# Group-normalised row-weighted column attention with a residual

A Trainium2 kernel in raw Bass, and a series of changes to it. Each change is traced through the code, then its result is given.

The kernel group-normalises `x`, derives a softmax weight per row by scoring every row against row 0, attends across the columns and adds the result to `x`. Each engine runs its own program inside one `nc.Block()`, and order between engines comes only from semaphores that instructions and DMAs increment. The setup loads weights, masks and six chunks of `x`, finds the largest weight magnitudes, and gathers statistics into `ST`. A loop over 24 chunks then transposes `X` through hand-assigned banks of `PS`, scales and shifts it into three rotating `XN` buffers, splits it into fp16 highs and lows, and computes the scores in banks 6 and 7. On the vector engine `step` waits on `s_dve` until the instruction inside it has completed, so that a later one on the same engine can read its result.

## The inputs

The reference program's inputs, by name, type and shape:

~~~text
x: float32 [1, 128, 192, 192]
L0_conv_Wq: float32 [192, 192]
L0_conv_Wk: float32 [192, 192]
L0_conv_Wv: float32 [192, 192]
L0_conv_Wq_s: float32 [192, 192]
L0_conv_Wk_s: float32 [192, 192]
L0_conv_res_mask: int32 [1, 192]
L0_conv_seq_mask: int32 [1, 128]
~~~

## The kernel

This version passes the check below. Parts that the changes do not touch are left out, as marked.

~~~python
import concourse.bass as bass
from concourse import mybir
from contextlib import ExitStack
fp32 = mybir.dt.float32
fp16 = mybir.dt.float16
int32 = mybir.dt.int32
ALU = mybir.AluOpType
ACT = mybir.ActivationFunctionType
AX = mybir.AxisListType
R, C, E, H = 128, 192, 192, 12
D = E // H
G, GC = 32, E // 32
P = 128
E1 = E - P
HALF = H // 2
EH = HALF * D
FMAX = 3.4028234663852886e38
EPS = 1e-5
U_SCALE = 0.125
SW_SCALE = 2.0
CI = 8
SI = (2, 4)
NXT = (2, 4)
CW = (2 * EH + E, 2 * EH)
RI = 16
NRC = R // RI
NV = 5
NCH = C // CI
XC = 32
NXC = C // XC
WQ, WK, WV, WQS, WKS = range(5)
def row_column_attention(nc, x, wq, wk, wv, wqs, wks, res_mask, seq_mask, out):
    xs = x.rearrange("b r c e -> (b r) c e")
    outs = out.rearrange("b r c e -> (b r) c e")
    xt_dram = nc.dram_tensor("xt_scratch", [NCH // 2, P, 6 * CI * R], fp16, kind="Internal").ap()
    v0_dram = nc.dram_tensor("v0_scratch", [P, R, 2 * E], fp16, kind="Internal").ap()
    v1_dram = nc.dram_tensor("v1_scratch", [2, E1, R, E], fp16, kind="Internal").ap()
    ctx = ExitStack()
    with ctx:
        def sb(name, shape, dt=fp32):
            return ctx.enter_context(nc.sbuf_tensor(name, shape, dt))
        def sem(name):
            return ctx.enter_context(nc.semaphore(name))
        BIG = sb("BIG", [P, C * E])
        X = BIG[:, :]
        AR = C * E // 2
        QA = BIG[:, 0:AR].bitcast(fp16).rearrange("p (m s) -> p m s", s=2 * C)
        KA = BIG[:, AR:2 * AR].bitcast(fp16).rearrange("p (m s) -> p m s", s=2 * C)
        TT = [BIG[:, c * CI * E:(c + 1) * CI * E].bitcast(fp16).rearrange("p (s t n) -> p t s n", t=3, s=2)
              for c in range(NCH)]
        VN = 3 * RI * E // 2
# ... lines 52 to 55 left out
        XO = [BIG[:, AR + 2 * k * RI * E:AR + 2 * (k + 1) * RI * E].rearrange("p (t r e) -> p t r e", t=2, e=E)
              for k in range(3)]
        EXTRA = sb("EXTRA", [P, 10496])
        place = [0]
        def part(n):
            place[0] += n
            return EXTRA[:, place[0] - n:place[0]]
        UH0, UL0, UH1, UL1 = (part(C * H // 2).bitcast(fp16) for _ in range(4))
        after_u = place[0]
        XN = [part(CI * E).rearrange("p (t n) -> p t n", t=3) for _ in range(3)]
        place[0] = after_u
        ST = part(G * NXC * 6).rearrange("p (g c s) -> p g c s", g=G, c=NXC)
        X0 = part(2 * E).rearrange("p (t n) -> p t n", t=2)
        AB = part(2 * 256).rearrange("p (t n) -> p t n", t=2)
        row_i = part(C).bitcast(int32)
        DM = part(G * 2 * NXC).rearrange("p (g k) -> p g k", g=G)
        place[0] = after_u + 3 * CI * E
        WKT = part(2 * 256).rearrange("p (t n) -> p t n", t=2)
        QM = part(4 * C).rearrange("p (t a n) -> p t a n", t=2, a=2)
        place[0] = 0
        XT = [part(3 * CI * R // 2).bitcast(fp16) for _ in range(4)]
        VS = [q.rearrange("p (i s) -> p i s", s=2 * E) for q in XT[2:4]]
        at_first = place[0]
        FLAT = part(C * H)
        at_tq = place[0]
        TQ = [part(4 * EH) for _ in range(4)]
        TQ = [[q[:, 0:SI[h] * EH].rearrange("p (m i) -> p m i", i=SI[h]) for q in TQ] for h in range(2)]
        AT = [EXTRA[:, o:o + HALF * 2 * C].bitcast(fp16).rearrange("p (h t n) -> p h t n", h=HALF, t=2)
              for o in (at_first, 0)]
        place[0] = at_tq
        LG = [part(2 * 256).rearrange("p (t n) -> p t n", t=2) for _ in range(2)]
        LLOW = [part(C) for _ in range(2)]
        V0 = V0 + [EXTRA[:, HALF * 2 * C:HALF * 2 * C + RI * E].bitcast(fp16)
                   .rearrange("p (r s e) -> p r s e", s=2, e=E)]
        OLOW = [EXTRA[:, at_tq + k * 512:at_tq + (k + 1) * 512] for k in range(3)]
        SW = sb("SW", [P, C * H])
        V1 = V1 + [SW[:, 0:RI * E // 2].bitcast(fp16).rearrange("p (r e) -> p r e", e=E)]
        W = SW[:, 0:5 * 2 * E].rearrange("p (w t n) -> p w t n", w=5, t=2)
        QX = SW[:, 5 * 2 * E:6 * 2 * E].rearrange("p (t n) -> p t n", t=2)
        WP = sb("WP", [P, 2, 2, sum(CW)], fp16)
        ident = sb("ident", [P, P])
        ones = sb("ones", [P, P])
        M01 = sb("M01", [P, 2, C])
        NEG = sb("NEG", [P, 2, C])
        small = sb("small", [P, 512])
        sp = [0]
        def col(n):
            sp[0] += n
            return small[:, sp[0] - n:sp[0]]
# ... lines 105 to 107 left out
        res01 = col(2)
        parity = col(2)
        mx5, m5t, mxb, rv5, d5 = col(5), col(1), col(5), col(5), col(5)
        alpha = col(1)
        s1, mean, s2, s3, var, y, t_n, y2 = (col(G) for _ in range(8))
        abc = col(6)
        smx, ssum, sinv = col(18), col(18), col(18)
        lmx, lsum, linv = col(2), col(2), col(2)
        row01 = M01[:, 1, :]
        PS = ctx.enter_context(nc.psum_tensor("PS", [P, 8, 512], fp32))
        GS = PS[:, 6, 2 * C:2 * C + 2 * G].rearrange("p (a g) -> p a g", a=2)
        s_x = [sem(f"x_loaded{c}") for c in range(NXC)]
        s_params = sem("params_loaded")
        STORES = 16 * 7
        s_wld = sem("weights_loaded")
        N_WEIGHTS = 5 * 3
        N_PARAMS = 2 + 4
        s_zero = sem("tiles_zeroed")
        s_const = sem("constants_ready")
        s_dve = sem("vector_step")
        s_wmax = sem("weight_max_ready")
        s_wmaxT = sem("weight_max_transposed")
        s_wd = sem("weight_max_diagonal")
        s_wb = sem("weight_max_everywhere")
        s_rv = sem("weight_scales_ready")
        s_wsc = sem("weights_scaled")
        s_wh = sem("weight_highs_ready")
        s_wl = sem("weight_lows_ready")
        s_wkt = sem("wks_and_x0_transposed")
        s_wkr = sem("wks_transposed_read")
        s_st1 = sem("row_means_summed")
        s_mm1 = sem("means_added")
        s_st2 = sem("squares_summed")
        s_mm2 = sem("squares_added")
        s_var = sem("variance_ready")
        s_std = sem("deviation_ready")
        s_ab = sem("scale_shift_rows")
        s_abT = sem("scale_shift_columns_psum")
        s_x0n = sem("x0_normalised")
        s_qs = sem("row_queries_psum")
        s_qm = sem("row_queries_masked")
        s_u = sem("score_vectors_psum")
        s_uh = sem("score_vector_highs")
        s_ul = sem("score_vectors_split")
        s_tr = sem("x_transposed")
        s_xn = sem("xnT_ready")
        s_h = sem("xnT_highs")
        s_l = sem("xnT_lows")
        s_sp = sem("xnT_stored")
        s_xc = sem("xnT_odd_tile_ready")
        s_ld = sem("xnT_even_tile_lows")
        s_sc = sem("scores_psum")
# ... lines 160 to 189 left out
        s_out = [sem(f"out_stored{k}") for k in range(3)]
        def when(eng, s, value):
            if not isinstance(value, int) or value > 0:
                eng.wait_ge(s, value)
        NG = [C // n for n in SI]
        SPT = [NXT[h] * CI // SI[h] for h in range(2)]
        TURNS = [NCH // n for n in NXT]
        def projected(h, g):
            ps = PS[:, 2 * (g % 4):2 * (g % 4) + 2, :]
            return ps if h == 0 else ps.rearrange("p a (b n) -> p (a b) n", b=2)
        REGIONS = [[(0, P // (n * CI), C + E1), (P // (n * CI), TURNS[h], E1)] for h, n in enumerate(NXT)]
        def u_out(eng, pu, k, high):
            for rows, dst_h, dst_l, n, src in (
                    (slice(0, P), UH0, UL0, H, lambda q: q[:, :, 0:C]),
                    (slice(0, E1), UH1, UL1, 2 * H, lambda q: q[:, :, C:2 * C:2]),
                    (slice(E1, P), UH1, UL1, 2 * H, lambda q: q[:, :, C + 1:2 * C:2])):
                off = 2 * k + (H if rows.start else 0)
                s = src(pu[rows]).rearrange("p h i -> p i h")
                dh = dst_h[rows].rearrange("p (i s) -> p i s", s=n)[:, :, off:off + 2]
                dl = dst_l[rows].rearrange("p (i s) -> p i s", s=n)[:, :, off:off + 2]
                if high:
                    ins = eng.activation(dh, s, ACT.Copy, scale=U_SCALE)
                else:
                    ins = eng.scalar_tensor_tensor(dl, s, U_SCALE, dh, ALU.mult, ALU.subtract)
            return ins
        W_PARTS = ((0, WQ, 0, EH), (EH, WK, 0, EH), (2 * EH, WV, 0, E),
                   (CW[0], WQ, EH, EH), (CW[0] + EH, WK, EH, EH))
        U_AT = [2, 3, 4, 5, 6, 7]
        scored_at, scored = {c: [] for c in range(NCH)}, 0
        for c in range(U_AT[-1] + 1, NCH):
            if 2 * scored + 2 <= c - 3:
                scored_at[c].append(scored)
                scored += 1
        scored_at[NCH] = list(range(scored, NCH // 2))
        PARTS = 3
        BLOCKS = C * H // P // PARTS
        PAIRS = NCH // 2 // PARTS
        def part_psum(p):
            return PS[:, 2 * p:2 * p + 2, :].rearrange("p a b -> p (a b)")[:, 0:BLOCKS * P]
        BUF = [4, 0, 1, 2, 3]
        BPC = H
        block = ctx.enter_context(nc.Block())
        @block.sync
        def _(sp):
            for c in range(NXC):
                if c == 1:
                    sp.wait_ge(s_wld, 16 * N_WEIGHTS)
                sp.dma_start(X[:, c * XC * E:(c + 1) * XC * E],
                             xs[:, c * XC:(c + 1) * XC, :].rearrange("r c e -> r (c e)")).then_inc(s_x[c], 16)
            for c in range(0, NCH, 2):
                sp.wait_ge(s_l, c + 2)
                sp.wait_ge(s_ld, c + 2)
                full = xt_dram[c // 2, :, 0:4 * CI * R].rearrange("p (c a n) -> p c a n", a=2, n=512)
# ... lines 243 to 249 left out
                for s in range(2):
                    to = rest[s * E1:(s + 1) * E1]
                    sp.dma_start(to[:, :, 0, :], mixed[0:E1, s::2, :]).then_inc(s_sp, 16)
                    sp.dma_start(to[:, :, 1, :], odd[E1:P, s::2, :]).then_inc(s_sp, 16)
            sp.wait_ge(s_sc, NCH // 2)
            sp.wait_ge(s_sp, STORES * NCH // 2)
            def load_xt(h, pair, odd, b):
                src = xt_dram[bass.ds(pair, 1), :, :].rearrange("a p n -> p (a n)")
                n0, n1 = 2 * CI * R, 4 * CI * R
                sp.dma_start(XT[b][:, 0:n0], src[:, odd * n0:(odd + 1) * n0]).then_inc(s_xt[h][b], 16)
                sp.dma_start(XT[b][:, n0:], src[:, n1 + odd * CI * R:n1 + (odd + 1) * CI * R]
                             ).then_inc(s_xt[h][b], 16)
            def store_v(c, b, second):
                for k in range(2):
                    if not second:
                        cols = slice(k * CI // 2, (k + 1) * CI // 2)
                        sp.dma_start(v0_dram[bass.ds(c * CI + k * CI // 2, CI // 2), :, :]
                                     .rearrange("i r s -> r i s"), VS[b][:, cols, :]).then_inc(s_vs[b], 16)
                    else:
                        sp.dma_start(v1_dram[k, bass.ds(c * CI - P, CI), :, :].rearrange("i r s -> r i s"),
                                     VS[b][:, :, k * E:(k + 1) * E]).then_inc(s_vs[b], 16)
            def first(t, b, second):
                c = 2 * t + b
                sp.wait_ge(s_pj[0], (c - 1) * (CI // SI[0]))
                load_xt(0, t, b, b)
                sp.wait_ge(s_kvl[0], (c - 1) * (CI // SI[0]))
                store_v(c - 2, b, second)
# ... lines 277 to 282 left out
            for b in range(2):
                sp.wait_ge(s_kvl[0], (NCH - 1 + b) * (CI // SI[0]))
                store_v(NCH - 2 + b, b, True)
            for b in range(4):
                if b == 2:
                    for k in range(2):
                        sp.wait_ge(s_vs[k], 32 * (NCH // 2))
                load_xt(1, b // 2, b % 2, b)
            with sp.Fori(1, TURNS[1]) as t:
# ... lines 292 to 294 left out
            def load_v(n, parts=(0, 1)):
                k, r0 = BUF[n % NV], n * RI
                to = (V0[k], V1[k])
                of = (v0_dram[:, r0:r0 + RI, :].rearrange("j r (s e) -> j r s e", s=2),
                      v1_dram[:, :, r0:r0 + RI, :].rearrange("s j r e -> (s j) r e"))
                for t in parts:
                    sp.dma_start(to[t], of[t]).then_inc(s_vl[n % NV], 16)
            def load_x(n, parts=(0, 1)):
                k, rows = n % 3, slice(n * RI, (n + 1) * RI)
                to = (XO[k][:, 0, :, :], XO[k][0:E1, 1, :, :])
                of = (xs[rows, 0:P, :].rearrange("r i e -> i r e"), xs[rows, P:C, :].rearrange("r i e -> i r e"))
                for t in parts:
                    sp.dma_start(to[t], of[t]).then_inc(s_xl[k], 16)
# ... lines 308 to 336 left out
        def _(pool):
            pool.memset(ident[:, :], 0.0).then_inc(s_zero, 1)
            pool.memset(ones[:, :], 1.0).then_inc(s_const, 1)
            pool.memset(UH1.bitcast(fp32), 0.0).then_inc(s_const, 1)
            pool.memset(UL1.bitcast(fp32), 0.0).then_inc(s_const, 1)
            pool.memset(res_i[:, :], 1).then_inc(s_zero, 1)
            pool.wait_ge(s_zero, 2)
            pool.affine_select(out=ident[:, :], in_=ident[:, :], compare_op=ALU.not_equal, fill=1.0,
                               base=0, pattern=[[-1, P]], channel_multiplier=1).then_inc(s_const, 1)
            pool.wait_ge(s_wh, 1)
            for col0, w, w0, n in W_PARTS:
                pool.tensor_tensor(WP[:, 1, :, col0:col0 + n], W[:, w, :, w0:w0 + n],
                                   WP[:, 0, :, col0:col0 + n], ALU.subtract).then_inc(s_wl, 1)
            for c in range(NCH):
                pool.wait_ge(s_h, c + 1)
                pool.tensor_tensor(TT[c][:, 1:3, 1, :], XN[c % 3][:, 1:3, :], TT[c][:, 1:3, 0, :],
                                   ALU.subtract).then_inc(s_l, 1)
            for h in range(2):
                for t0, t1, low in REGIONS[h]:
                    with pool.Fori(t0, t1) as t:
                        for g in range(SPT[h]):
                            n = SPT[h] * t + g
                            pool.wait_ge(s_qh[h], n + 1)
                            pool.tensor_tensor(QA[:, :, bass.ds(SI[h] * n + low, SI[h])], TQ[h][g % 4],
                                               QA[:, :, bass.ds(SI[h] * n, SI[h])],
                                               ALU.subtract).then_inc(s_ql[h], 1)
            for n in range(NRC):
                for hp in range(HALF):
                    m = n * HALF + hp
                    pool.wait_ge(s_ol, m + 1)
                    pool.wait_ge(s_ad, 2 * m + 2)
                    o = XO[n % 3][0:E1, 1, :, hp * 2 * D:(hp + 1) * 2 * D]
                    pool.tensor_tensor(o, o, OLOW[m % 3][0:E1, :].rearrange("p (r e) -> p r e", r=RI),
                                       ALU.add).then_inc(s_lo, 1)
        @block.scalar
        def _(act):
            for k, w in enumerate((wq, wk, wv, wqs, wks)):
                act.dma_start(W[:, k, 0, :], w[0:P, :]).then_inc(s_wld, 16)
                act.dma_start(W[0:E1, k, 1, :], w[P:E, :]).then_inc(s_wld, 16)
                act.dma_start(W[E1:P, k, 1, :], w[P:E, :]).then_inc(s_wld, 16)
            act.dma_start(X0[:, 0, :], xs[0, 0:P, :]).then_inc(s_params, 16)
            act.dma_start(X0[0:E1, 1, :], xs[0, P:C, :]).then_inc(s_params, 16)
            act.dma_start(seq_i[:, :], seq_mask.rearrange("a r -> r a")).then_inc(s_params, 16)
            act.wait_ge(s_zero, 2)
            act.dma_start(res_i[:, 0:1], res_mask[:, 0:P].rearrange("a r -> r a")).then_inc(s_params, 16)
            act.dma_start(res_i[0:E1, 1:2], res_mask[:, P:C].rearrange("a r -> r a")).then_inc(s_params, 16)
            act.dma_start(row_i, res_mask.partition_broadcast(P).rearrange("p a r -> p (a r)")
                          ).then_inc(s_params, 16)
            act.wait_ge(s_rv, 1)
            for k in range(5):
# ... lines 387 to 392 left out
            act.wait_ge(s_var, 1)
            nc.scalar.activation(t_n, var, ACT.Sqrt).then_inc(s_std, 1)
            def xn_high(c):
                act.wait_ge(s_xn, c + 1)
                act.wait_ge(s_xc, c + 1)
                nc.scalar.copy(TT[c][:, :, 0, :], XN[c % 3]).then_inc(s_h, 1)
            act.wait_ge(s_const, 4)
            act.wait_ge(s_x0n, 1)
            for c in range(NCH):
                act.wait_ge(s_tr, c + 1)
                when(act, s_l, c - 2)
                when(act, s_ld, c - 2)
                nc.scalar.activation(XN[c % 3][:, 2, :], PS[:, 3 * (c % 2) + 2, :], ACT.Identity,
                                     bias=abc[:, 5:6], scale=abc[:, 2:3]).then_inc(s_xc, 1)
                if c:
                    xn_high(c - 1)
                if c in U_AT:
                    k = U_AT.index(c)
                    act.wait_ge(s_u, k + 1)
                    u_out(nc.scalar, PS[:, 6:8, :], k, True).then_inc(s_uh, 1)
            xn_high(NCH - 1)
            for p in range(PARTS):
                act.wait_ge(s_ssh, p + 1)
                fp = FLAT[:, p * BLOCKS * R:(p + 1) * BLOCKS * R]
                nc.scalar.activation(fp, fp, ACT.Exp).then_inc(s_sex, 1)
            for p in range(PARTS):
                act.wait_ge(s_swt, p + 1)
                nc.scalar.copy(SW[:, p * BLOCKS * P:(p + 1) * BLOCKS * P], part_psum(p)).then_inc(s_sw, 1)
            for h in range(2):
                def q_high(n, g):
                    act.wait_ge(s_tq[h], n + 1)
                    nc.scalar.copy(QA[:, :, bass.ds(SI[h] * n, SI[h])], TQ[h][g % 4]).then_inc(s_qh[h], 1)
                def body(t):
                    for g in range(SPT[h]):
                        n = SPT[h] * t + g
                        ps = projected(h, g)
                        b, at = divmod(g * SI[h], CI)
                        act.wait_ge(s_pj[h], n + 1)
                        if h == 0:
                            if at == 0:
                                when(act, s_vs[b], 32 * t)
                            nc.scalar.copy(VS[b][:, at:at + SI[h], 0:E],
                                           ps[:, :, 2 * EH:2 * EH + E]).then_inc(s_kvh[h], 1)
                        nc.scalar.copy(KA[:, :, bass.ds(SI[h] * n, SI[h])],
# ... lines 437 to 443 left out
                def attention_high(k):
                    act.wait_ge(s_att[h], k + 1)
                    nc.scalar.copy(AT[h][:, k, :, 0:C],
                                   PS[:, 4 + k % 2, 0:2 * C].rearrange("p (t n) -> p t n", t=2)
                                   ).then_inc(s_ath[h], 1)
                for k in range(HALF):
                    act.wait_ge(s_qk[h], k + 1)
                    when(act, s_lr[h], k - 1)
                    nc.scalar.copy(LLOW[k % 2][0:E1, :], PS[E1:P, 2 * (k % 2) + 1, 0:C]).then_inc(s_ll[h], 1)
                    act.wait_ge(s_ls[h], k + 1)
# ... lines 454 to 457 left out
            for m in range(NRC * HALF):
                act.wait_ge(s_av, 2 * m + 2)
                when(act, s_lo, m - 2)
                nc.scalar.activation(OLOW[m % 3][0:E1, :], PS[E1:P, (2 * m + 1) % 8, :], ACT.Copy,
                                     scale=mxb[0:E1, WV:WV + 1]).then_inc(s_ol, 1)
        @block.vector
        def _(dve):
            v = nc.vector
            count = [0]
            def step(ins):
                count[0] += 1
                ins.then_inc(s_dve, 1)
                dve.wait_ge(s_dve, count[0])
            def statistics(c, groups=(0, G)):
                dve.wait_ge(s_x[c], 16)
                xv = X[:, c * XC * E:(c + 1) * XC * E].rearrange("p (i e) -> p i e", e=E)
                for g in range(*groups):
                    ins = v.bn_stats(ST[:, g, c, :], xv[:, :, g * GC:(g + 1) * GC])
                return ins
            statistics(0)
            dve.wait_ge(s_const, 4)
            dve.wait_ge(s_wld, 16 * N_WEIGHTS)
            dve.wait_ge(s_params, 16 * N_PARAMS)
            v.tensor_scalar(res01, res_i[:, :], 0, None, ALU.not_equal)
            v.tensor_scalar(seq01, seq_i[:, :], 0, None, ALU.not_equal)
            step(v.tensor_scalar(row01, row_i, 0, None, ALU.not_equal))
            v.tensor_scalar(M01[:, 0, :], row01, res01[:, 0:1], None, ALU.mult)
            step(v.tensor_scalar(seqneg, seq01, -1.0, FMAX, ALU.add, ALU.mult))
            step(v.tensor_scalar(M01[:, 1, :], row01, res01[:, 1:2], None, ALU.mult))
            v.tensor_scalar(NEG[:, :, :], M01[:, :, :], -1.0, FMAX, ALU.add, ALU.mult)
            v.tensor_reduce(parity, ident[:, :].rearrange("p (g a s) -> p a g s", a=2, s=D), AX.XY, ALU.add)
            v.tensor_reduce(mx5, W.rearrange("p w t n -> p w (t n)"), AX.X, ALU.max,
                            apply_absolute_value=True).then_inc(s_wmax, 1)
            statistics(1, (0, G // 2))
            dve.wait_ge(s_wmaxT, 1)
            step(v.tensor_reduce(m5t[0:5, :], PS[0:5, 0, 0:P], AX.X, ALU.max))
            v.tensor_scalar(d5[0:5, :], ident[0:5, 0:5], m5t[0:5, :], None, ALU.mult).then_inc(s_wd, 1)
            statistics(1, (G // 2, G))
            dve.wait_ge(s_wb, 1)
            step(v.tensor_scalar(mxb, PS[:, 1, 0:5], 1e-30, None, ALU.max))
            v.reciprocal(rv5, mxb).then_inc(s_rv, 1)
            step(v.tensor_tensor(alpha, mxb[:, WQ:WQ + 1], mxb[:, WK:WK + 1], ALU.mult))
            step(v.tensor_scalar(alpha, alpha, 0.17677669529663687 / C ** 0.5 / SW_SCALE, None, ALU.mult))
            step(v.tensor_tensor(seqscale, mxb[:, WQS:WQS + 1], mxb[:, WKS:WKS + 1], ALU.mult))
            step(v.tensor_scalar(seqscale, seqscale, seq01, 1.0 / D ** 0.5 / U_SCALE, ALU.mult, ALU.mult))
            statistics(2)
            dve.wait_ge(s_wkt, 1)
            v.tensor_copy(WKT[:, 0, :], PS[:, 2, 0:256])
            v.tensor_copy(WKT[0:E1, 1, :], PS[0:E1, 2, 256:512]).then_inc(s_wkr, 1)
            for c in range(3, NXC):
                ins = statistics(c)
            step(ins)
            sv = ST.rearrange("p g c (a s) -> p g (c a) s", s=3)
            K = 2 * NXC
            n_sub = XC * GC // 2
            v.tensor_reduce(s1, sv[:, :, :, 1], AX.X, ALU.add).then_inc(s_st1, 1)
            step(v.tensor_reduce(s3, sv[:, :, :, 2], AX.X, ALU.add))
            dve.wait_ge(s_mm1, 1)
            step(v.tensor_scalar(mean, GS[:, 0, :], 1.0 / (K * R), None, ALU.mult))
            step(v.tensor_tensor(DM, sv[:, :, :, 1], mean.unsqueeze(2).to_broadcast([P, G, K]), ALU.subtract))
            step(v.tensor_tensor(DM, DM, DM, ALU.mult))
            step(v.tensor_reduce(s2, DM, AX.X, ALU.add))
            v.scalar_tensor_tensor(s2, s2, float(n_sub), s3, ALU.mult, ALU.add).then_inc(s_st2, 1)
            dve.wait_ge(s_mm2, 1)
            v.tensor_scalar(var, GS[:, 1, :], 1.0 / (n_sub * K * R), EPS, ALU.mult,
                            ALU.add).then_inc(s_var, 1)
            dve.wait_ge(s_std, 1)
            step(v.reciprocal(y, t_n))
            step(v.tensor_tensor(t_n, y, y, ALU.mult))
            step(v.tensor_tensor(t_n, t_n, var, ALU.mult))
            step(v.tensor_scalar(t_n, t_n, -0.5, 1.5, ALU.mult, ALU.add))
            step(v.tensor_tensor(y, y, t_n, ALU.mult))
            step(v.scalar_tensor_tensor(y2, mean, -1.0, y, ALU.mult, ALU.mult))
            for k, q in enumerate((y, y2)):
                step(v.tensor_copy(AB[:, k, 0:E].rearrange("p (g s) -> p g s", s=GC),
                                   q.unsqueeze(2).to_broadcast([P, G, GC])))
            v.tensor_copy(AB[:, :, E:256], AB[:, :, 0:E1]).then_inc(s_ab, 1)
            dve.wait_ge(s_abT, 1)
            step(v.tensor_copy(abc, PS[:, 7, 0:6]))
            v.tensor_scalar(QX[:, 0, :], PS[:, 6, 0:C], abc[:, 0:1], abc[:, 3:4], ALU.mult, ALU.add)
            v.tensor_scalar(QX[0:E1, 1, :], PS[0:E1, 6, C:2 * C], abc[0:E1, 1:2], abc[0:E1, 4:5],
                            ALU.mult, ALU.add).then_inc(s_x0n, 1)
            def mask_row_queries():
                dve.wait_ge(s_qs, 1)
                for a in range(2):
                    v.tensor_scalar(QM[:, 0, a, :], PS[:, 7, 0:C], parity[:, a:a + 1], None, ALU.mult)
                for a in range(2):
                    ins = v.tensor_scalar(QM[0:E1, 1, a, :], PS[0:E1, 7, C:2 * C], parity[0:E1, a:a + 1], None,
                                          ALU.mult)
                ins.then_inc(s_qm, 1)
            def score(m):
                if m == 0:
                    dve.wait_ge(s_wl, len(W_PARTS))
                dve.wait_ge(s_sc, m + 1)
                v.tensor_scalar(SW[:, 2 * m * CI * H:2 * (m + 1) * CI * H], PS[:, 6 + m % 2, 0:2 * CI * H],
                                seqscale, seqneg, ALU.mult, ALU.add).then_inc(s_se, 1)
            def low(c):
                dve.wait_ge(s_h, c + 1)
                v.tensor_tensor(TT[c][:, 0, 1, :], XN[c % 3][:, 0, :], TT[c][:, 0, 0, :],
                                ALU.subtract).then_inc(s_ld, 1)
            for c in range(NCH):
                dve.wait_ge(s_tr, c + 1)
                when(dve, s_l, c - 2)
                when(dve, s_ld, c - 2)
                for k in range(2):
                    ins = v.tensor_scalar(XN[c % 3][:, k, :], PS[:, 3 * (c % 2) + k, :], abc[:, k:k + 1],
                                          abc[:, 3 + k:4 + k], ALU.mult, ALU.add)
                ins.then_inc(s_xn, 1)
                if c == 1:
                    mask_row_queries()
                if c >= 2:
                    low(c - 2)
                if c in U_AT:
                    k = U_AT.index(c)
                    dve.wait_ge(s_uh, k + 1)
                    u_out(v, PS[:, 6:8, :], k, False).then_inc(s_ul, 1)
                for k in scored_at.get(c - 1, []):
                    score(k)
            low(NCH - 2)
            for m in scored_at[NCH - 1]:
                score(m)
            low(NCH - 1)
            def part(p):
                cols = slice(p * BLOCKS, (p + 1) * BLOCKS)
                return (FLAT.rearrange("p (k r) -> p k r", r=R)[:, cols, :], smx[:, cols], ssum[:, cols],
                        sinv[:, cols])
            for p in range(PARTS):
# ... lines 585 to 587 left out
                step(v.tensor_reduce(top, st, AX.X, ALU.max))
                dve.wait_ge(s_l, NCH if p == PARTS - 1 else NCH - 1)
                v.tensor_tensor(flat, st, top.unsqueeze(2).to_broadcast([P, BLOCKS, R]),
                                ALU.subtract).then_inc(s_ssh, 1)
                if p < len(scored_at[NCH]):
                    score(scored_at[NCH][p])
            for p in range(PARTS):
                flat, _, total, inv = part(p)
                dve.wait_ge(s_sex, p + 1)
                step(v.tensor_reduce(total, flat, AX.X, ALU.add))
                step(v.reciprocal(inv, total))
                step(v.tensor_scalar(inv, inv, SW_SCALE, None, ALU.mult))
                v.tensor_tensor(flat, flat, inv.unsqueeze(2).to_broadcast([P, BLOCKS, R]),
                                ALU.mult).then_inc(s_snm, 1)
# ... lines 602 to 632 left out
                def attention_low(k):
                    dve.wait_ge(s_ath[h], k + 1)
                    pa = PS[:, 4 + k % 2, 0:2 * C].rearrange("p (t n) -> p t n", t=2)
                    for lo, hi, to in ((P, C, C), (0, P, C + E1)):
                        ins = v.tensor_tensor(AT[h][:, k, :, to:to + hi - lo], pa[:, :, lo:hi],
                                              AT[h][:, k, :, lo:hi], ALU.subtract)
                    ins.then_inc(s_atl[h], 1)
# ... lines 640 to 667 left out
            for m in range(NRC * BPC):
# ... lines 669 to 674 left out
                v.scalar_tensor_tensor(o, PS[0:rows, m % 8, :].rearrange("p (r e) -> p r e", r=RI),
                                       mxb[0:rows, WV:WV + 1], o, ALU.mult, ALU.add).then_inc(s_ad, 1)
        @block.tensor
        def _(pe):
            mm = nc.tensor.matmul
            pe.wait_ge(s_const, 4)
            pe.wait_ge(s_wmax, 1)
            nc.tensor.transpose(PS[0:5, 0, 0:P], mx5, ident[:, :]).then_inc(s_wmaxT, 1)
            pe.wait_ge(s_wd, 1)
            mm(PS[:, 1, 0:5], ones[0:5, :], d5[0:5, :], start=True, stop=True).then_inc(s_wb, 1)
            pe.wait_ge(s_wsc, 1)
            nc.tensor.transpose(PS[:, 2, 0:P], W[:, WKS, 0, 0:P], ident[:, :])
            nc.tensor.transpose(PS[:, 2, P:E], W[0:E1, WKS, 1, 0:P], ident[0:E1, 0:E1])
            nc.tensor.transpose(PS[:, 2, E:256], W[0:E1, WKS, 0, 0:P], ident[0:E1, 0:E1])
            nc.tensor.transpose(PS[0:E1, 2, 256:384], W[:, WKS, 0, P:E], ident[:, :])
            nc.tensor.transpose(PS[0:E1, 2, 384:448], W[0:E1, WKS, 1, P:E], ident[0:E1, 0:E1])
            nc.tensor.transpose(PS[0:E1, 2, 448:512], W[0:E1, WKS, 0, P:E], ident[0:E1, 0:E1])
            nc.tensor.transpose(PS[:, 6, 0:P], X0[:, 0, 0:P], ident[:, :])
            nc.tensor.transpose(PS[:, 6, P:C], X0[0:E1, 1, 0:P], ident[0:E1, 0:E1])
            nc.tensor.transpose(PS[0:E1, 6, C:C + P], X0[:, 0, P:E], ident[:, :])
            nc.tensor.transpose(PS[0:E1, 6, C + P:2 * C], X0[0:E1, 1, P:E], ident[0:E1, 0:E1]).then_inc(s_wkt, 1)
            def x_transposes(c):
                when(pe, s_xn, c - 1)
                when(pe, s_xc, c - 1)
                for q in range(CI // 2):
                    for k in range(3):
                        at = (c * CI + 2 * q) * E + k * P
                        ins = nc.tensor.transpose(PS[:, 3 * (c % 2) + k, q * P:(q + 1) * P], X[:, at:at + P],
                                                  ident[:, :])
                ins.then_inc(s_tr, 1)
            pe.wait_ge(s_wkr, 1)
            pe.wait_ge(s_x[0], 16)
            x_transposes(0)
            x_transposes(1)
            pe.wait_ge(s_st1, 1)
            mm(GS[:, 0, :], ones[:, :], s1, start=True, stop=True).then_inc(s_mm1, 1)
            pe.wait_ge(s_st2, 1)
            mm(GS[:, 1, :], ones[:, :], s2, start=True, stop=True).then_inc(s_mm2, 1)
            pe.wait_ge(s_ab, 1)
            for k in range(2):
                for t, e0 in enumerate((0, P, E1)):
                    ins = mm(PS[:, 7, 3 * k + t:3 * k + t + 1], AB[0:1, k, e0:e0 + P],
                             ones[0:1, 0:1], start=True, stop=True)
            ins.then_inc(s_abT, 1)
            def row_queries():
                pe.wait_ge(s_x0n, 1)
                for m, (lo, n) in enumerate(((0, P), (P, E1))):
                    po = PS[0:n, 7, m * C:(m + 1) * C]
                    mm(po, W[:, WQS, 0, lo:lo + n], QX[:, 0, :], start=True, stop=False)
                    ins = mm(po, W[0:E1, WQS, 1, lo:lo + n], QX[0:E1, 1, :], start=False, stop=True)
                ins.then_inc(s_qs, 1)
            def score_vectors(k):
                pe.wait_ge(s_qm, 1)
                when(pe, s_ul, k)
                for hd in (2 * k, 2 * k + 1):
                    t, row, par = hd // 8, 32 * ((hd % 8) // 2), hd % 2
                    for o, n, e0, cols in ((0, C // 2, 0, QM[row:row + 32, t, par, 0:C:2]),
                                           (C // 2, C // 2, E1, QM[row:row + 32, t, par, 1:C:2]),
                                           (C, C, P, QM[row:row + 32, t, par, :])):
                        ins = mm(PS[:, 6 + par, o:o + n], WKT[row:row + 32, t, e0:e0 + P], cols,
                                 start=True, stop=True)
                ins.then_inc(s_u, 1)
            def scores(m):
                pe.wait_ge(s_l, 2 * m + 2)
                pe.wait_ge(s_ld, 2 * m + 2)
                pe.wait_ge(s_ul, len(U_AT))
                when(pe, s_se, m - 1)
                first = True
                for q in range(CI):
                    j = m * CI + q
                    tt, q2 = TT[2 * m + q // (CI // 2)], q % (CI // 2)
                    for a in range(2):
                        for s, u in ((0, UH0), (0, UL0), (1, UH0)):
                            mm(PS[:, 6 + m % 2, (2 * q + a) * H:(2 * q + a + 1) * H],
                               tt[:, 2 * a, s, q2 * P:(q2 + 1) * P],
                               u[:, (a * C // 2 + j) * H:(a * C // 2 + j + 1) * H],
                               start=first, stop=False, skip_group_check=True)
                            first = False
                    for s, u in ((0, UH1), (0, UL1), (1, UH1)):
                        ins = mm(PS[:, 6 + m % 2, 2 * q * H:(2 * q + 2) * H], tt[:, 1, s, q2 * P:(q2 + 1) * P],
                                 u[:, j * 2 * H:(j + 1) * 2 * H], start=False, stop=True,
                                 skip_group_check=True)
                ins.then_inc(s_sc, 1)
            row_queries()
            for c in range(2, NCH):
                x_transposes(c)
                if c in U_AT:
                    score_vectors(U_AT.index(c))
                for m in scored_at[c]:
                    scores(m)
            def part_transposes(p, src):
                for k in range(BLOCKS):
                    ins = nc.tensor.transpose(part_psum(p)[:, k * P:(k + 1) * P],
                                              src[:, (p * BLOCKS + k) * P:(p * BLOCKS + k + 1) * P], ident[:, :])
                return ins
            for p in range(PARTS):
                pe.wait_ge(s_xn, NCH if p else NCH - 1)
                pe.wait_ge(s_xc, NCH if p else NCH - 1)
                pe.wait_ge(s_se, PAIRS * (p + 1))
                part_transposes(p, SW).then_inc(s_stt, 1)
                if p < len(scored_at[NCH]):
                    scores(scored_at[NCH][p])
            for p in range(PARTS):
                pe.wait_ge(s_snm, p + 1)
                part_transposes(p, FLAT).then_inc(s_swt, 1)
            pe.wait_ge(s_wl, len(W_PARTS))
            for h in range(2):
                wc = slice(h * CW[0], h * CW[0] + CW[h])
                def body(t):
                    for g in range(SPT[h]):
                        n = SPT[h] * t + g
                        b, at = divmod(g * SI[h], CI)
                        if at == 0:
                            pe.wait_ge(s_xt[h][b], 32 * (t + 1))
                        when(pe, s_kvl[h], n - 3)
                        if h == 0 and isinstance(t, int) and g < PARTS:
                            pe.wait_ge(s_sw, g + 1)
                        ps = projected(h, g)
                        for i in range(SI[h]):
                            il = at + i
                            po = ps[:, i, 0:CW[h]]
                            slot = (il % 2) * (CI // 2) + il // 2
# ... lines 797 to 808 left out
                def transposes(k):
                    lg = LG[k % 2]
                    pe.wait_ge(s_at[h], k + 1)
                    when(pe, s_atl[h], k - 1)
                    pb = PS[:, 4 + k % 2, :]
                    nc.tensor.transpose(pb[:, 0:P], lg[:, 0, 0:P], ident[:, :])
                    nc.tensor.transpose(pb[:, P:C], lg[0:E1, 1, 0:P], ident[0:E1, 0:E1])
                    nc.tensor.transpose(pb[:, C:C + P], lg[:, 0, P:256], ident[:, :])
                    nc.tensor.transpose(pb[:, C + P:2 * C], lg[0:E1, 1, P:256],
                                        ident[0:E1, 0:E1]).then_inc(s_att[h], 1)
                pe.wait_ge(s_ql[h], NG[h])
                pe.wait_ge(s_kvl[h], NG[h])
# ... lines 821 to 861 left out
_INS = ["x", "L0_conv_Wq", "L0_conv_Wk", "L0_conv_Wv", "L0_conv_Wq_s", "L0_conv_Wk_s",
        "L0_conv_res_mask", "L0_conv_seq_mask"]
def kernel(**inputs):
# ... lines 865 to 870 left out
    for name in _INS:
        a = _np.ascontiguousarray(inputs[name])
        arrays[f"in_{name}"] = a
        args.append(nc.dram_tensor(f"in_{name}", a.shape, _mybir.dt.from_np(a.dtype), kind="ExternalInput").ap())
    args.append(nc.dram_tensor("out_x", (1, R, C, E), _mybir.dt.float32, kind="ExternalOutput").ap())
# ... lines 876 to 879 left out
~~~

## The check

Each version is built for the chip and then run in the instruction-level simulator with its race detector on. The run must end, and the outputs must be finite and agree with the reference within bounds. A version can fail by a data race (a PSUM bank conflict among them), a semaphore race, a deadlock, NaN or inf, wrong values, a read of memory that it has not written, or a refusal by the build. The simulator fills memory that was never written with NaN and refuses most reads of bytes that still belong to an earlier tile.

## Change 1, to the kernel above

~~~diff
--- before.py
+++ after.py
@@ -476,7 +476,6 @@
                 return ins
             statistics(0)
             dve.wait_ge(s_const, 4)
-            dve.wait_ge(s_wld, 16 * N_WEIGHTS)
             dve.wait_ge(s_params, 16 * N_PARAMS)
             v.tensor_scalar(res01, res_i[:, :], 0, None, ALU.not_equal)
             v.tensor_scalar(seq01, seq_i[:, :], 0, None, ALU.not_equal)
~~~

The vector engine no longer waits for `s_wld` before its setup steps and keeps the wait for `s_params` there. Two things are to be checked: whether `s_params` at `16 * N_PARAMS` still covers every mask load that the next vector instructions read, and whether all fifteen loads into `W` are known to have landed when the reduction into `mx5` reads it.

`N_PARAMS = 2 + 4` puts the remaining wait at 96. The loads counted on `s_params` are two into `X0`, one into `seq_i`, two into `res_i` and one into `row_i`. Six loads of 16 make 96, which is the whole sum, so the wait needs every one of them. The instructions into `res01`, `seq01` and `row01` read landed masks.

The scalar queue issues the fifteen loads into `W` before `act.dma_start(X0[:, 0, :], xs[0, 0:P, :])`. The weight loads have 128 or 64 rows and this `X0` load has 128, so each is split over all 16 DMA engines. The Trainium skill (DMA: Bandwidth & Descriptors) states that an engine's increment for a load is a strongly ordered write, which lands only after every earlier write from that engine. The count of 96 contains the `X0` increment of each of the 16 engines, and each stands behind that engine's share of all fifteen weight loads. `W` is complete when the reduction into `mx5` reads it.

Verdict: it passes the check.

Result: the version passed the check.

## Change 2, to the kernel above

~~~diff
--- before.py
+++ after.py
@@ -492,7 +492,6 @@
             dve.wait_ge(s_wmaxT, 1)
             step(v.tensor_reduce(m5t[0:5, :], PS[0:5, 0, 0:P], AX.X, ALU.max))
             v.tensor_scalar(d5[0:5, :], ident[0:5, 0:5], m5t[0:5, :], None, ALU.mult).then_inc(s_wd, 1)
-            statistics(1, (G // 2, G))
             dve.wait_ge(s_wb, 1)
             step(v.tensor_scalar(mxb, PS[:, 1, 0:5], 1e-30, None, ALU.max))
             v.reciprocal(rv5, mxb).then_inc(s_rv, 1)
@@ -500,11 +499,10 @@
             step(v.tensor_scalar(alpha, alpha, 0.17677669529663687 / C ** 0.5 / SW_SCALE, None, ALU.mult))
             step(v.tensor_tensor(seqscale, mxb[:, WQS:WQS + 1], mxb[:, WKS:WKS + 1], ALU.mult))
             step(v.tensor_scalar(seqscale, seqscale, seq01, 1.0 / D ** 0.5 / U_SCALE, ALU.mult, ALU.mult))
-            statistics(2)
             dve.wait_ge(s_wkt, 1)
             v.tensor_copy(WKT[:, 0, :], PS[:, 2, 0:256])
-            v.tensor_copy(WKT[0:E1, 1, :], PS[0:E1, 2, 256:512]).then_inc(s_wkr, 1)
-            for c in range(3, NXC):
+            step(v.tensor_copy(WKT[0:E1, 1, :], PS[0:E1, 2, 256:512]))
+            for c in range(1, NXC):
                 ins = statistics(c)
             step(ins)
             sv = ST.rearrange("p g c (a s) -> p g (c a) s", s=3)
@@ -513,13 +511,13 @@
             v.tensor_reduce(s1, sv[:, :, :, 1], AX.X, ALU.add).then_inc(s_st1, 1)
             step(v.tensor_reduce(s3, sv[:, :, :, 2], AX.X, ALU.add))
             dve.wait_ge(s_mm1, 1)
-            step(v.tensor_scalar(mean, GS[:, 0, :], 1.0 / (K * R), None, ALU.mult))
+            step(v.tensor_scalar(mean, PS[:, 1, 0:G], 1.0 / (K * R), None, ALU.mult))
             step(v.tensor_tensor(DM, sv[:, :, :, 1], mean.unsqueeze(2).to_broadcast([P, G, K]), ALU.subtract))
             step(v.tensor_tensor(DM, DM, DM, ALU.mult))
             step(v.tensor_reduce(s2, DM, AX.X, ALU.add))
             v.scalar_tensor_tensor(s2, s2, float(n_sub), s3, ALU.mult, ALU.add).then_inc(s_st2, 1)
             dve.wait_ge(s_mm2, 1)
-            v.tensor_scalar(var, GS[:, 1, :], 1.0 / (n_sub * K * R), EPS, ALU.mult,
+            v.tensor_scalar(var, PS[:, 0, 0:G], 1.0 / (n_sub * K * R), EPS, ALU.mult,
                             ALU.add).then_inc(s_var, 1)
             dve.wait_ge(s_std, 1)
             step(v.reciprocal(y, t_n))
@@ -693,23 +691,10 @@
             nc.tensor.transpose(PS[:, 6, P:C], X0[0:E1, 1, 0:P], ident[0:E1, 0:E1])
             nc.tensor.transpose(PS[0:E1, 6, C:C + P], X0[:, 0, P:E], ident[:, :])
             nc.tensor.transpose(PS[0:E1, 6, C + P:2 * C], X0[0:E1, 1, P:E], ident[0:E1, 0:E1]).then_inc(s_wkt, 1)
-            def x_transposes(c):
-                when(pe, s_xn, c - 1)
-                when(pe, s_xc, c - 1)
-                for q in range(CI // 2):
-                    for k in range(3):
-                        at = (c * CI + 2 * q) * E + k * P
-                        ins = nc.tensor.transpose(PS[:, 3 * (c % 2) + k, q * P:(q + 1) * P], X[:, at:at + P],
-                                                  ident[:, :])
-                ins.then_inc(s_tr, 1)
-            pe.wait_ge(s_wkr, 1)
-            pe.wait_ge(s_x[0], 16)
-            x_transposes(0)
-            x_transposes(1)
             pe.wait_ge(s_st1, 1)
-            mm(GS[:, 0, :], ones[:, :], s1, start=True, stop=True).then_inc(s_mm1, 1)
+            mm(PS[:, 1, 0:G], ones[:, :], s1, start=True, stop=True).then_inc(s_mm1, 1)
             pe.wait_ge(s_st2, 1)
-            mm(GS[:, 1, :], ones[:, :], s2, start=True, stop=True).then_inc(s_mm2, 1)
+            mm(PS[:, 0, 0:G], ones[:, :], s2, start=True, stop=True).then_inc(s_mm2, 1)
             pe.wait_ge(s_ab, 1)
             for k in range(2):
                 for t, e0 in enumerate((0, P, E1)):
@@ -755,13 +740,22 @@
                                  u[:, j * 2 * H:(j + 1) * 2 * H], start=False, stop=True,
                                  skip_group_check=True)
                 ins.then_inc(s_sc, 1)
-            row_queries()
-            for c in range(2, NCH):
-                x_transposes(c)
+            for c in range(NCH):
+                b = c % 2
+                when(pe, s_xn, c - 1)
+                when(pe, s_xc, c - 1)
+                for q in range(CI // 2):
+                    for k in range(3):
+                        at = (c * CI + 2 * q) * E + k * P
+                        ins = nc.tensor.transpose(PS[:, 3 * b + k, q * P:(q + 1) * P], X[:, at:at + P],
+                                                  ident[:, :])
+                ins.then_inc(s_tr, 1)
+                if c == 0:
+                    row_queries()
                 if c in U_AT:
                     score_vectors(U_AT.index(c))
-                for m in scored_at[c]:
-                    scores(m)
+                for k in scored_at[c]:
+                    scores(k)
             def part_transposes(p, src):
                 for k in range(BLOCKS):
                     ins = nc.tensor.transpose(part_psum(p)[:, k * P:(k + 1) * P],
~~~

The change gathers the statistics of chunks 1 onward after the `WKT` copies, moves the two group sums into `PS` banks 1 and 0, and starts all x transposes after the scale and shift, without `s_wkr`. Two things are to be checked: whether every read of banks 0 and 1 finishes before their next write, and whether the `WKT` copies have read bank 2 before a transpose overwrites it.

Bank 1 first holds `PS[:, 1, 0:5]`, read by the stepped instruction into `mxb`. Its next write, the matmul on `s1`, waits for `s_st1`, which the vector engine increments after that step. The stepped instruction into `mean` reads the sum. Bank 0 holds the transposed `mx5`, read by the stepped reduction into `m5t` before `s_st2` admits the matmul on `s2`. The instruction into `var` reads that sum and increments `s_var`; the scalar engine answers with `s_std`, and `s_ab` follows on the vector engine. The x transposes come after `pe.wait_ge(s_ab, 1)`, hence after all four reads.

Bank 2 is read by the two copies into `WKT`. The vector queue is strict FIFO, and the second copy is inside `step`, which holds the engine until that copy completes. `s_ab` is incremented later on the same engine, so the transposes of chunk 0 into banks 0 to 2 find bank 2 already read. Their source is loaded too: `statistics` has waited for all six `s_x[c]` before `s_st1`.

Verdict: it passes the check.

Result: the version passed the check.

## Change 3, to the kernel above

~~~diff
--- before.py
+++ after.py
@@ -233,7 +233,7 @@
         def _(sp):
             for c in range(NXC):
                 if c == 1:
-                    sp.wait_ge(s_wld, 16 * N_WEIGHTS)
+                    sp.wait_ge(s_params, 16 * N_PARAMS)
                 sp.dma_start(X[:, c * XC * E:(c + 1) * XC * E],
                              xs[:, c * XC:(c + 1) * XC, :].rearrange("r c e -> r (c e)")).then_inc(s_x[c], 16)
             for c in range(0, NCH, 2):
@@ -370,10 +370,11 @@
                                        ALU.add).then_inc(s_lo, 1)
         @block.scalar
         def _(act):
+            act.wait_ge(s_zero, 2)
             for k, w in enumerate((wq, wk, wv, wqs, wks)):
-                act.dma_start(W[:, k, 0, :], w[0:P, :]).then_inc(s_wld, 16)
-                act.dma_start(W[0:E1, k, 1, :], w[P:E, :]).then_inc(s_wld, 16)
-                act.dma_start(W[E1:P, k, 1, :], w[P:E, :]).then_inc(s_wld, 16)
+                act.dma_start(W[:, k, 0, :], w[0:P, :]).then_inc(s_params, 16)
+                act.dma_start(W[0:E1, k, 1, :], w[P:E, :]).then_inc(s_params, 16)
+                act.dma_start(W[E1:P, k, 1, :], w[P:E, :]).then_inc(s_params, 16)
             act.dma_start(X0[:, 0, :], xs[0, 0:P, :]).then_inc(s_params, 16)
             act.dma_start(X0[0:E1, 1, :], xs[0, P:C, :]).then_inc(s_params, 16)
             act.dma_start(seq_i[:, :], seq_mask.rearrange("a r -> r a")).then_inc(s_params, 16)
~~~

The weight loads now increment `s_params` instead of `s_wld`, the scalar queue waits for `s_zero` before them, and the sync queue waits for `s_params` before chunk 1. Two things are to be checked: whether `s_params` at `16 * N_PARAMS` means that all loads counted on it have landed, and whether every remaining wait for `s_wld` can be met.

`N_PARAMS = 2 + 4` is unchanged, so the sync wait asks for 96. After the diff fifteen weight loads and six parameter loads increment `s_params`: 21 × 16 = 336. The scalar queue passes `s_zero` and issues the first eighteen with no wait between them. The Trainium skill (DMA: Bandwidth & Descriptors) says that a load's 16 consists of separate increments from engines that finish independently, so loads in flight on one semaphore fill each other's count. Six whole loads give 96, and so do eight engines through eight loads with eight engines through four: 64 + 32. The wait in `if c == 1:` can be met by different sets of loads, which is a semaphore race.

The diff holds a second fault. `dve.wait_ge(s_wld, 16 * N_WEIGHTS)` still asks for 240, while the three lines that supplied 15 × 16 to `s_wld` now feed `s_params`. The vector queue would stand there for ever. That stall becomes a deadlock only once the other queues have run dry, whereas the sync queue reaches its wait while the loads are landing.

Verdict: it fails with a semaphore race.

Result: the version failed with a semaphore race.

~~~text
SemaphoreRace: SP (I-54) waits for semaphore $106 params_loaded >= 96, which can be met by Activation (I-1241) (incremented it to 16), Activation (I-1242) (incremented it to 32), Activation (I-1243) (incremented it to 48), Activation (I-1244) (incremented it to 64), Activation (I-1245) (incremented it to 80), Activation (I-1246) (incremented it to 96) and also by Activation (I-1255) (incremented it to 240), Activation (I-1256) (incremented it to 256), Activation (I-1257) (incremented it to 272), Activation (I-1258) (incremented it to 288), Activation (I-1260) (incremented it to 304), Activation (I-1261) (incremented it to 320): on hardware the wait may pass after either.
~~~

## Change 4, on top of change 2

~~~diff
--- before.py
+++ after.py
@@ -115,13 +115,10 @@
         lmx, lsum, linv = col(2), col(2), col(2)
         row01 = M01[:, 1, :]
         PS = ctx.enter_context(nc.psum_tensor("PS", [P, 8, 512], fp32))
-        GS = PS[:, 6, 2 * C:2 * C + 2 * G].rearrange("p (a g) -> p a g", a=2)
         s_x = [sem(f"x_loaded{c}") for c in range(NXC)]
         s_params = sem("params_loaded")
         STORES = 16 * 7
-        s_wld = sem("weights_loaded")
-        N_WEIGHTS = 5 * 3
-        N_PARAMS = 2 + 4
+        N_PARAMS = 5 * 3 + 2 + 4
         s_zero = sem("tiles_zeroed")
         s_const = sem("constants_ready")
         s_dve = sem("vector_step")
@@ -134,7 +131,6 @@
         s_wh = sem("weight_highs_ready")
         s_wl = sem("weight_lows_ready")
         s_wkt = sem("wks_and_x0_transposed")
-        s_wkr = sem("wks_transposed_read")
         s_st1 = sem("row_means_summed")
         s_mm1 = sem("means_added")
         s_st2 = sem("squares_summed")
@@ -214,7 +210,7 @@
             return ins
         W_PARTS = ((0, WQ, 0, EH), (EH, WK, 0, EH), (2 * EH, WV, 0, E),
                    (CW[0], WQ, EH, EH), (CW[0] + EH, WK, EH, EH))
-        U_AT = [2, 3, 4, 5, 6, 7]
+        U_AT = [1, 2, 3, 4, 5, 6]
         scored_at, scored = {c: [] for c in range(NCH)}, 0
         for c in range(U_AT[-1] + 1, NCH):
             if 2 * scored + 2 <= c - 3:
@@ -233,7 +229,7 @@
         def _(sp):
             for c in range(NXC):
                 if c == 1:
-                    sp.wait_ge(s_wld, 16 * N_WEIGHTS)
+                    sp.wait_ge(s_params, 16 * N_PARAMS)
                 sp.dma_start(X[:, c * XC * E:(c + 1) * XC * E],
                              xs[:, c * XC:(c + 1) * XC, :].rearrange("r c e -> r (c e)")).then_inc(s_x[c], 16)
             for c in range(0, NCH, 2):
@@ -370,14 +366,14 @@
                                        ALU.add).then_inc(s_lo, 1)
         @block.scalar
         def _(act):
+            act.wait_ge(s_zero, 2)
             for k, w in enumerate((wq, wk, wv, wqs, wks)):
-                act.dma_start(W[:, k, 0, :], w[0:P, :]).then_inc(s_wld, 16)
-                act.dma_start(W[0:E1, k, 1, :], w[P:E, :]).then_inc(s_wld, 16)
-                act.dma_start(W[E1:P, k, 1, :], w[P:E, :]).then_inc(s_wld, 16)
+                act.dma_start(W[:, k, 0, :], w[0:P, :]).then_inc(s_params, 16)
+                act.dma_start(W[0:E1, k, 1, :], w[P:E, :]).then_inc(s_params, 16)
+                act.dma_start(W[E1:P, k, 1, :], w[P:E, :]).then_inc(s_params, 16)
             act.dma_start(X0[:, 0, :], xs[0, 0:P, :]).then_inc(s_params, 16)
             act.dma_start(X0[0:E1, 1, :], xs[0, P:C, :]).then_inc(s_params, 16)
             act.dma_start(seq_i[:, :], seq_mask.rearrange("a r -> r a")).then_inc(s_params, 16)
-            act.wait_ge(s_zero, 2)
             act.dma_start(res_i[:, 0:1], res_mask[:, 0:P].rearrange("a r -> r a")).then_inc(s_params, 16)
             act.dma_start(res_i[0:E1, 1:2], res_mask[:, P:C].rearrange("a r -> r a")).then_inc(s_params, 16)
             act.dma_start(row_i, res_mask.partition_broadcast(P).rearrange("p a r -> p (a r)")
@@ -468,15 +464,14 @@
                 count[0] += 1
                 ins.then_inc(s_dve, 1)
                 dve.wait_ge(s_dve, count[0])
-            def statistics(c, groups=(0, G)):
+            def statistics(c):
                 dve.wait_ge(s_x[c], 16)
                 xv = X[:, c * XC * E:(c + 1) * XC * E].rearrange("p (i e) -> p i e", e=E)
-                for g in range(*groups):
+                for g in range(G):
                     ins = v.bn_stats(ST[:, g, c, :], xv[:, :, g * GC:(g + 1) * GC])
                 return ins
             statistics(0)
             dve.wait_ge(s_const, 4)
-            dve.wait_ge(s_wld, 16 * N_WEIGHTS)
             dve.wait_ge(s_params, 16 * N_PARAMS)
             v.tensor_scalar(res01, res_i[:, :], 0, None, ALU.not_equal)
             v.tensor_scalar(seq01, seq_i[:, :], 0, None, ALU.not_equal)
@@ -488,7 +483,6 @@
             v.tensor_reduce(parity, ident[:, :].rearrange("p (g a s) -> p a g s", a=2, s=D), AX.XY, ALU.add)
             v.tensor_reduce(mx5, W.rearrange("p w t n -> p w (t n)"), AX.X, ALU.max,
                             apply_absolute_value=True).then_inc(s_wmax, 1)
-            statistics(1, (0, G // 2))
             dve.wait_ge(s_wmaxT, 1)
             step(v.tensor_reduce(m5t[0:5, :], PS[0:5, 0, 0:P], AX.X, ALU.max))
             v.tensor_scalar(d5[0:5, :], ident[0:5, 0:5], m5t[0:5, :], None, ALU.mult).then_inc(s_wd, 1)
~~~

The change counts weight loads on `s_params`, deletes `GS`, `s_wkr`, `s_wld` and the half-range statistics call, and moves each `U_AT` entry one chunk earlier. Two things are to be checked: whether `score_vectors(0)` at chunk 1 can get `s_qm` from `mask_row_queries` without a cycle of waits, and whether `s_params` at `16 * N_PARAMS` stands for exactly the loads now counted on it.

At chunk 0 the tensor engine issues its transposes, then `row_queries()`, which waits for `s_x0n` and increments `s_qs`. `s_x0n` comes from the vector engine ahead of its chunk loop. At chunk 1 the transposes wait for nothing, since `c - 1` is 0, and raise `s_tr` to 2; only then does `score_vectors(0)` wait for `s_qm`. The vector engine at chunk 1 needs `s_tr` at 2, writes `XN`, and runs `mask_row_queries`, whose `s_qs` is already on its way. `s_qm` releases `s_u`, the scalar engine answers with `s_uh`, and the vector engine reaches `s_ul`. No wait in this chain depends on a later link. `scores(0)` moves from chunk 8 to chunk 7 with `U_AT` and still waits for `s_ul` at 6, which the vector engine gives in its chunk 6.

The loads on `s_params` are 15 into `W`, two into `X0` and four of masks: 21, and `16 * N_PARAMS` is 336. Both waits, on sync and on vector, ask for that full total, so no subset of increments meets them. The scalar queue issues all 21 after `s_zero` reaches 2, which the pool memsets of `ident` and `res_i` supply, and none waits for sync or vector. The deleted half-range call is covered: `for c in range(1, NXC):` writes all 32 groups of chunk 1.

Verdict: it passes the check.

Result: the version passed the check.

## Change 5, on top of change 4

~~~diff
--- before.py
+++ after.py
@@ -374,6 +374,7 @@
             act.dma_start(X0[:, 0, :], xs[0, 0:P, :]).then_inc(s_params, 16)
             act.dma_start(X0[0:E1, 1, :], xs[0, P:C, :]).then_inc(s_params, 16)
             act.dma_start(seq_i[:, :], seq_mask.rearrange("a r -> r a")).then_inc(s_params, 16)
+            act.wait_ge(s_zero, 2)
             act.dma_start(res_i[:, 0:1], res_mask[:, 0:P].rearrange("a r -> r a")).then_inc(s_params, 16)
             act.dma_start(res_i[0:E1, 1:2], res_mask[:, P:C].rearrange("a r -> r a")).then_inc(s_params, 16)
             act.dma_start(row_i, res_mask.partition_broadcast(P).rearrange("p a r -> p (a r)")
@@ -400,12 +401,12 @@
                 when(act, s_ld, c - 2)
                 nc.scalar.activation(XN[c % 3][:, 2, :], PS[:, 3 * (c % 2) + 2, :], ACT.Identity,
                                      bias=abc[:, 5:6], scale=abc[:, 2:3]).then_inc(s_xc, 1)
-                if c:
-                    xn_high(c - 1)
                 if c in U_AT:
                     k = U_AT.index(c)
                     act.wait_ge(s_u, k + 1)
                     u_out(nc.scalar, PS[:, 6:8, :], k, True).then_inc(s_uh, 1)
+                if c:
+                    xn_high(c - 1)
             xn_high(NCH - 1)
             for p in range(PARTS):
                 act.wait_ge(s_ssh, p + 1)
@@ -529,14 +530,13 @@
             v.tensor_scalar(QX[:, 0, :], PS[:, 6, 0:C], abc[:, 0:1], abc[:, 3:4], ALU.mult, ALU.add)
             v.tensor_scalar(QX[0:E1, 1, :], PS[0:E1, 6, C:2 * C], abc[0:E1, 1:2], abc[0:E1, 4:5],
                             ALU.mult, ALU.add).then_inc(s_x0n, 1)
-            def mask_row_queries():
-                dve.wait_ge(s_qs, 1)
-                for a in range(2):
-                    v.tensor_scalar(QM[:, 0, a, :], PS[:, 7, 0:C], parity[:, a:a + 1], None, ALU.mult)
-                for a in range(2):
-                    ins = v.tensor_scalar(QM[0:E1, 1, a, :], PS[0:E1, 7, C:2 * C], parity[0:E1, a:a + 1], None,
-                                          ALU.mult)
-                ins.then_inc(s_qm, 1)
+            dve.wait_ge(s_qs, 1)
+            for a in range(2):
+                v.tensor_scalar(QM[:, 0, a, :], PS[:, 7, 0:C], parity[:, a:a + 1], None, ALU.mult)
+            for a in range(2):
+                ins = v.tensor_scalar(QM[0:E1, 1, a, :], PS[0:E1, 7, C:2 * C], parity[0:E1, a:a + 1], None,
+                                      ALU.mult)
+            ins.then_inc(s_qm, 1)
             def score(m):
                 if m == 0:
                     dve.wait_ge(s_wl, len(W_PARTS))
@@ -555,8 +555,6 @@
                     ins = v.tensor_scalar(XN[c % 3][:, k, :], PS[:, 3 * (c % 2) + k, :], abc[:, k:k + 1],
                                           abc[:, 3 + k:4 + k], ALU.mult, ALU.add)
                 ins.then_inc(s_xn, 1)
-                if c == 1:
-                    mask_row_queries()
                 if c >= 2:
                     low(c - 2)
                 if c in U_AT:
~~~

The row-query masking moves ahead of the vector chunk loop, the scalar engine runs `u_out` before `xn_high(c - 1)`, and a second wait for `s_zero` is added. Two things are to be checked: whether `s_qs` can arrive before the vector engine has produced any `s_xn`, and whether the scalar wait for `s_u` ahead of `xn_high(c - 1)` closes no cycle through `s_h`, `s_ld` and `s_ul`.

The tensor engine's chunk 0 calls `when(pe, s_xn, c - 1)` with -1, which is no wait. Its transposes need only `X` and `s_ab`, and `row_queries()` needs `s_x0n`, which the vector engine increments on the instruction into `QX[0:E1, 1, :]` just ahead of its wait for `s_qs`. So `s_qs` arrives before any `s_xn`, and `s_qm` is given ahead of the loop.

For chunk c from 1 to 6 the scalar engine now waits for `s_u` at c before raising `s_h` to c. Take c = 3. `s_u` at 3 needs `s_tr` at 4, which needs `s_xn` and `s_xc` at 2, and `s_ul` at 2. The vector engine gives `s_ul` at 2 in its chunk 2, after `low(0)`, which needs `s_h` at 1, and after `s_uh` at 2. The scalar engine gave `s_h` at 1 in chunk 1 and `s_uh` at 2 in chunk 2. Its own `s_ld` and `s_l` waits at 1 also need `s_h` at 1, and nothing of chunk 3 or later. Every link goes back to an earlier chunk or to an earlier step of the same chunk, so no circle closes. The second `act.wait_ge(s_zero, 2)` repeats a count already reached.

Verdict: it passes the check.

Result: the version passed the check.
